# A change to a kernel

A Trainium2 kernel in raw Bass. Each change is traced through the code before it is run; then its result is given, and at the end why.

## The inputs

From the reference program:

~~~python
kernel_name = 'mk_sandwich_d1_jaxref_r8_37dac5'
~~~

The reference program's inputs, by name, type and shape:

~~~text
L0_attn_x: float32 [2, 1024, 128]
L0_attn_gamma_in: float32 [128]
L0_attn_Wq: float32 [128, 1024]
L0_attn_Wk: float32 [128, 1024]
L0_attn_Wv: float32 [128, 1024]
L0_attn_gnn_w: float32 [2, 64, 64]
L0_attn_gnn_b: float32 [2, 64]
L0_attn_lin_w: float32 [64, 64]
L0_attn_lin_b: float32 [64]
L0_attn_Wo: float32 [1024, 128]
L0_attn_gamma_out: float32 [128]
L0_ffn_wqkv: float32 [2, 128, 1536]
L0_ffn_q_scale: float32 [2, 64]
L0_ffn_k_scale: float32 [2, 64]
L0_ffn_wo: float32 [2, 512, 128]
L0_ffn_ln_g: float32 [2, 128]
L0_ffn_ln_b: float32 [2, 128]
L0_ffn_w1: float32 [2, 128, 682]
L0_ffn_b1: float32 [2, 682]
L0_ffn_w2: float32 [2, 341, 128]
L0_ffn_b2: float32 [2, 128]
~~~

## The kernel

This version passes the check below. Parts that the changes do not touch are left out, as marked.

~~~python
from contextlib import ExitStack
import numpy as np
import concourse.bass as bass
from concourse import mybir
F32 = mybir.dt.float32
F32R = mybir.dt.float32r
BF16 = mybir.dt.bfloat16
ACT = mybir.ActivationFunctionType
ALU = mybir.AluOpType
AX = mybir.AxisListType
P = 128
NB, NT, DM = 2, 1024, 128
NBLK = NT // P
HA, DH = 16, 64
# ... lines 15 to 17 left out
DEPTH = 2
# ... lines 19 to 21 left out
NH = NB * HA
NA = DEPTH * 16
NG = NA // 4
# ... lines 25 to 31 left out
    def up(self, key):
        self.n += 1
        assert self.at[key] == self.n, (key, self.at[key], self.n)
        return self.sem
# ... lines 36 to 39 left out
    def wait_ge(self, sem, value):
        if self.met.get(id(sem), 0) < value:
            self.met[id(sem)] = value
            self.e.wait_ge(sem, value)
# ... lines 44 to 46 left out
    def up(self):
        self.n += 1
        return self.sem
    def now(self):
        return self.sem, self.n
def f32(ap):
    return ap.bitcast(F32)
def program(nc, I, OUT):
    with ExitStack() as ctx:
# ... lines 56 to 59 left out
        def sem(name):
            return ctx.enter_context(nc.semaphore(name))
        def signal(name, events):
            return Signal(sem(name), list(events))
        def tile(n):
            return sb(ctx, [P, n])[:, :]
        PS = ctx.enter_context(nc.psum_tensor("PS", [P, 8 * 512], F32))
        def bank(k, n=1):
            return PS[:, k * 512:(k + n) * 512]
        x0 = sb(ctx, [P, 16, DM])
        identF = sb(ctx, [P, P])
# ... lines 71 to 133 left out
        eD = [sb1([P, 8]) for _ in range(2)]
        RT = sb1([66, NT])
        RT2 = sb1([P, NT])
        gZ = [sb1([P, 4, 8]) for _ in range(2)]
        t1 = sb1([P, 8, DH])
        t3 = sb1([P, 8, DH])
        fF = [sb1([P, 8, DH]) for _ in range(2)]
# ... lines 141 to 143 left out
        OFT = sb1([P, NT])
        w0d, ini = OFT[:, 0:P], OFT[:, P:260].rearrange("p (a n) -> p a n", a=2)
        LW, LBc, linw = OFT[0:DH, 260:388], OFT[0:DH, 388:516], OFT[0:DH, 516:580]
# ... lines 147 to 158 stand in the diff
            b1.append(own_or_v(6))
# ... lines 160 to 179 stand in the diff
        PT = tile(1536).rearrange("p (c n) -> p c n", c=3)
        xn = Y = X
# ... lines 182 to 185 left out
        for c in range(2):
            for jb in range(4 * c + 4):
                i0 = max(c * 512, jb * P)
                n = (c + 1) * 512 - i0
                tiles.append((c, jb, i0, n, off))
                off += n
        NTL = len(tiles)
        UNITS = [(7, 0), (1, 0), (3, 0), (6, 1), (5, 0), (4, 0), (0, 0), (6, 0), (2, 0), (7, 1), (5, 1), (4, 1)]
        QB, KB, VB, OB, SB, TB, FB = 0, 1, 2, 3, 4, 6, 7
# ... lines 195 to 197 left out
        def due(k, o):
            q, r = divmod(k - 6, 4)
            q -= o // 4
            return [q] if k < NA and r == o % 4 and 0 <= q < NG else []
# ... lines 202 to 208 left out
        groups = range(NG)
# ... lines 210 to 217 left out
        p_proj = signal("p_proj", halves)
        p_pv = signal("p_pv", [(t, c) for t in range(0, NH, 2) for c in range(2)])
        p_max = signal("p_max", maxes)
        p_row = signal("p_row", heads)
        p_sc = signal("p_sc", by_tile)
# ... lines 223 to 283 left out
        p_xT = signal("p_xT", groups)
        p_qk = signal("p_qk", blocks)
        p_v = signal("p_v", blocks)
# ... lines 287 to 289 left out
        p_o = signal("p_o", blocks)
        p_wo = signal("p_wo", blocks)
        p_sh = signal("p_sh", groups)
        p_hT = signal("p_hT", groups)
        gates = [(q, c) for q in range(NG - 1) for c in (1, 0, 2)] + [(NG - 1, c) for c in range(3)]
        ups = [(q, c) for q in groups for c in range(3)]
        p_gate = signal("p_gate", gates)
# ... lines 297 to 302 stand in the diff
        a_ex = signal("a_ex", cores)
        a_eT = signal("a_eT", cores)
        a_oT = signal("a_oT", blocks)
        a_sh = signal("a_sh", groups)
# ... lines 307 to 313 stand in the diff
        d_rm = signal("d_rm", blocks)
        d_rot = signal("d_rot", blocks)
# ... lines 316 to 320 left out
        d_up = signal("d_up", ups)
        d_dn = signal("d_dn", groups)
        w_tab = signal("w_tab", range(2))
        w_pw = signal("w_pw", blocks)
        w_sh = signal("w_sh", groups)
        s_out = sem("s_out")
        s_vs = [sem(f"vs{i}") for i in range(4)]
# ... lines 328 to 330 left out
        ld = {n: sem("l_" + n) for n in ("xa", "xb", "xc", "id", "wq", "wk", "gin", "wv", "w0", "wv2", "cm", "wg", "ww1",
                                         "wo", "lw", "lb", "gb", "wqkv0", "wqkv1", "gout", "tab0", "tab1", "s0", "s1", "band", "shm",
# ... lines 333 to 340 left out
        def vs_ready(a):
            i = a % 4
            return s_vs[i], 16 * sum(1 if b % 8 == 7 else 2 for b in range(i, a + 1, 4))
        def fb_before(use):
            order = [("xT", 2), ("xT", 3)]
            for q in range(NG - 1):
                order.append(("sh", q))
                if q:
                    order.append(("dn", q - 1))
                if 4 <= q + 3 < NG:
                    order.append(("xT", q + 3))
                order += [("hT", q), ("gate", q, 1), ("gate", q, 0)]
                if q < NG - 2:
                    order += [("gate", q, 2), ("up", q, 0), ("up", q, 1), ("up", q, 2)]
            order += [("hT", NG - 1), ("dn", NG - 1)]
            i = order.index(use)
            if i == 0:
# ... lines 358 to 364 stand in the diff
            e.dma_start(x0[:, 0:4, :], x_tiles[:, 0:4, :]).then_inc(ld["xa"], 16)
            e.dma_start(gam_in[:], I["L0_attn_gamma_in"].rearrange("(d a) -> d a", a=1)).then_inc(ld["gin"], 16)
            e.dma_start(x0[:, 4:8, :], x_tiles[:, 4:8, :]).then_inc(ld["xb"], 16)
            e.dma_start(identF[:], I["c_ident"]).then_inc(ld["id"], 16)
            e.dma_start(WqD[:], I["L0_attn_Wq"].rearrange("f (h d) -> f h d", h=HA)).then_inc(ld["wq"], 16)
            e.dma_start(WkD[:], I["L0_attn_Wk"].rearrange("f (h d) -> f h d", h=HA)).then_inc(ld["wk"], 16)
            e.dma_start(Wv, I["L0_attn_Wv"]).then_inc(ld["wv"], 16)
            q.wait_ge(*d_zero["w0d"])
            for t in range(2):
                e.dma_start(w0d[t * DH:(t + 1) * DH, t * DH:(t + 1) * DH], I["L0_attn_gnn_w"][0]).then_inc(ld["w0"], 16)
            e.dma_start(WV2[:, :, 0:DH], I["L0_attn_Wv"].rearrange("f (h d) -> f h d", h=HA)).then_inc(ld["wv2"], 16)
            e.dma_start(cm, I["c_causal"].rearrange("a p d -> p a d")).then_inc(ld["cm"], 16)
            for t in range(2):
                e.dma_start(gb[:, t, :], I["L0_attn_gnn_b"][t:t + 1, :].broadcast_to([P, DH])).then_inc(ld["gb"], 16)
            def part(t):
                r = t % RB
                for c in range(2):
                    sl = slice(c * 512, (c + 1) * 512)
# ... lines 383 to 395 left out
            def tables(l):
                if l == 0:
                    q.wait_ge(*w_wd[NH - 1])
                for f in range(2):
                    e.dma_start(tabl[l][:, f], I["c_rot"][f].rearrange("(k p) s d -> p k s d", p=P)).then_inc(ld[f"tab{l}"], 16)
                if l == 0:
                    q.wait_ge(*w_wr[NH - 2])
                for s, name in enumerate(("L0_ffn_q_scale", "L0_ffn_k_scale")):
                    src = I[name][l:l + 1, :]
                    e.dma_start(qks[l][:, 0, s, :], src.broadcast_to([P, DH])).then_inc(ld[f"s{l}"], 16)
                    e.dma_start(qks[l][:, 1, s, 0:32], src[:, 32:64].broadcast_to([P, 32])).then_inc(ld[f"s{l}"], 16)
                    e.dma_start(qks[l][:, 1, s, 32:64], src[:, 0:32].broadcast_to([P, 32])).then_inc(ld[f"s{l}"], 16)
            def weights(l):
                e.dma_start(wo[l], I["L0_ffn_wo"][l].rearrange("(c p) n -> p c n", p=P)).then_inc(ld[f"wo{l}"], 16)
                w = ld[f"w{l}_"]
                e.dma_start(w1[l], I["L0_ffn_w1"][l]).then_inc(w, 16)
                e.dma_start(w2[l][:, 0:2, :], I["L0_ffn_w2"][l][0:256, :].rearrange("(c p) n -> p c n", p=P)).then_inc(w, 16)
                e.dma_start(w2[l][0:85, 2, :], I["L0_ffn_w2"][l][256:HID, :]).then_inc(w, 16)
                e.dma_start(w2[l][85:86, 2, :], I["L0_ffn_b2"][l:l + 1, :]).then_inc(w, 16)
                e.dma_start(lnp[l][:, 0:1], I["L0_ffn_ln_g"][l].rearrange("(d a) -> d a", a=1)).then_inc(w, 16)
                e.dma_start(lnp[l][:, 1:2], I["L0_ffn_ln_b"][l].rearrange("(d a) -> d a", a=1)).then_inc(w, 16)
                for f in range(2):
                    for c, n in CH:
                        src = I["L0_ffn_b1"][l, f * HID + c * P:f * HID + c * P + n].rearrange("(d a) -> d a", a=1)
                        e.dma_start(b1[l][0:n, 3 * f + c:3 * f + c + 1], src).then_inc(w, 16)
# ... lines 421 to 423 left out
            e.dma_start(WG[:, 0:DH], I["c_ident"][0:66, 0:DH]).then_inc(ld["wg"], 16)
            e.dma_start(WG[0:DH, DH:P], I["L0_attn_gnn_w"][0]).then_inc(ld["wg"], 16)
            e.dma_start(WG[:, P:130], I["c_ident"][0:66, 64:66]).then_inc(ld["wg"], 16)
            for t in range(2):
                e.dma_start(WW1[t * DH:(t + 1) * DH, :], I["L0_attn_gnn_w"][1]).then_inc(ld["ww1"], 16)
            e.dma_start(WO[0:DH, :, :], I["L0_attn_Wo"].rearrange("(h e) n -> e h n", h=HA)).then_inc(ld["wo"], 16)
            e.dma_start(linw[:], I["L0_attn_lin_w"]).then_inc(ld["lw"], 16)
            e.dma_start(linb[:], I["L0_attn_lin_b"].rearrange("(d a) -> d a", a=1)).then_inc(ld["lb"], 16)
            e.dma_start(x0[:, 8:16, :], x_tiles[:, 8:16, :]).then_inc(ld["xc"], 16)
            mrow(0)
            for t in range(1, NH):
# ... lines 435 to 439 left out
                if t == 4:
                    e.dma_start(bandF, I["c_band"].rearrange("s p n -> p s n")).then_inc(ld["band"], 16)
                    e.dma_start(shm, I["c_shift"].rearrange("s p n -> p s n")).then_inc(ld["shm"], 16)
                    e.dma_start(gam_out[:], I["L0_attn_gamma_out"].rearrange("(a d) -> a d", a=1).broadcast_to([P, DM])).then_inc(ld["gout"], 16)
                if t == NH - 3:
                    tables(0)
# ... lines 446 to 456 stand in the diff
                q.wait_ge(*a_vv[a])
# ... lines 458 to 466 stand in the diff
                e.dma_start(OUT[b].rearrange("(k p) d -> p k d", p=P)[:, kb:kb + 4, :], x0[:, k0:k0 + 4, :]).then_inc(s_out, 16)
            values(0)
# ... lines 469 to 478 left out
        def tensor(e):
# ... lines 480 to 488 left out
            def values(g):
# ... lines 490 to 492 left out
                m.then_inc(p_val.up(("T", g)), 1)
            def mixed(g):
                q.wait_ge(*a_val["T", 1])
# ... lines 496 to 500 left out
            def head0(c):
# ... lines 502 to 509 left out
                m.then_inc(p_proj.up((0, c)), 1)
            def linear(g, b):
# ... lines 512 to 515 left out
                elif g < 5:
                    q.wait_ge(*d_lin["LB"])
                    q.wait_ge(ld["wo"], 16)
# ... lines 519 to 528 left out
            def proj(t, c, b):
# ... lines 530 to 542 left out
                e.matmul(bank(b), W[:, 0, :], xl[:, x0_:x1_], start=False, stop=True).then_inc(p_proj.up((t, c)), 1)
# ... lines 544 to 570 left out
            def smax(t, k):
# ... lines 572 to 582 left out
                lo, hi = c * 512, min((ib + 1) * P, (c + 1) * 512)
# ... lines 584 to 592 left out
            def scores(t, k):
# ... lines 594 to 607 left out
                e.matmul(b[:, 0:n], K2[r][:, jb * P:(jb + 1) * P], Q2[r][:, i0:i0 + n], start=False,
                         stop=True).then_inc(p_sc.up((t, k)), 1)
# ... lines 610 to 689 left out
            def xT(g, bk=FB):
                l, k0, b, kb = of(4 * g)
                q.wait_ge(*(d_nm[NH - 1] if g < 2 else fb_before(("xT", g))))
                if l == 0:
                    q.wait_ge(*(d_ln["mid", 2, k0] if b else w_ln["mid", 2, k0 + 2]))
                else:
                    q.wait_ge(*d_dn[g - 4])
                for r in range(4):
                    m = e.transpose(bank(bk)[:, r * P:(r + 1) * P], X[:, k0 + r, :], identF[:])
# ... lines 699 to 715 stand in the diff
            head0(1)
            values(0)
# ... lines 718 to 728 left out
            for k in range(4, NTL):
# ... lines 730 to 811 left out
            e.transpose(bank(7)[:, 0:P], identF[:], identF[:]).then_inc(fence[0].up(0), 1)
# ... lines 813 to 823 left out
            def scores2(a):
                if a >= NA:
                    return
                l, k, b, kb = of(a)
                q.wait_ge(*d_band[0])
                q.wait_ge(*a_qk[a, 1])
                q.wait_ge(*d_fz["KT"])
# ... lines 831 to 840 left out
            def eT(a):
                if a >= NA:
                    return
                for j in range(2):
                    q.wait_ge(*a_ex[a, j])
                    q.wait_ge(*d_en[a, j])
                    for c in range(4):
                        m = e.transpose(bank(SB + j)[:, c * P:(c + 1) * P], E[a % 2][:, 4 * j + c, :], identF[:])
                    m.then_inc(p_te.up((a, j)), 1)
            def av2(a):
                if not 0 <= a < NA:
                    return
                l, k, b, kb = of(a)
                q.wait_ge(*a_oT[a - 1])
                q.wait_ge(*vs_ready(a))
                if kb:
                    q.wait_ge(*vs_ready(a - 1))
                else:
                    q.wait_ge(*d_fz["VS"])
# ... lines 860 to 870 stand in the diff
                    return
                l = a // 16
                if a + 3 < NA:
                    q.wait_ge(*a_vv[a + 3])
# ... lines 875 to 877 left out
                q.wait_ge(ld[f"wo{l}"], 16)
                for c in range(4):
                    m = e.matmul(bank(VB)[:, 0:P], OT[:, c * P:(c + 1) * P], wo[l][:, c, :], start=(c == 0), stop=(c == 3))
                m.then_inc(p_wo.up(a), 1)
            def shift(g, b=FB):
                l, k0, bt, kb = of(4 * g)
                q.wait_ge(*(fb_before(("sh", g)) if b == FB else a_qk[NA - 1, 1]))
                q.wait_ge(ld["shm"], 16)
                q.wait_ge(*d_add[4 * g + 3])
                r0 = 0 if kb else 1
# ... lines 888 to 891 left out
            def hT(g):
                q.wait_ge(*fb_before(("hT", g)))
# ... lines 894 to 897 left out
            def gate(g, c, b=FB, free=None):
                l, n = g // 4, CH[c][1]
                q.wait_ge(*(free or fb_before(("gate", g, c))))
                q.wait_ge(*a_hf[g])
                q.wait_ge(ld[f"w{l}_"], 192)
                e.matmul(bank(b)[0:n, :], w1[l][:, HID + c * P:HID + c * P + n], HF, start=True,
                         stop=True).then_inc(p_gate.up((g, c)), 1)
            def up(g, c, b=FB, free=None):
                l, n = g // 4, CH[c][1]
                q.wait_ge(*(free or fb_before(("up", g, c))))
                e.matmul(bank(b)[0:n, :], w1[l][:, c * P:c * P + n], HF, start=True, stop=True).then_inc(p_up.up((g, c)), 1)
            def down(g, b=FB, free=None):
                l = g // 4
                q.wait_ge(*(free or fb_before(("dn", g))))
                q.wait_ge(*d_up[g, 2])
# ... lines 913 to 967 left out
        def scalar(e):
# ... lines 969 to 982 left out
            def values(g):
                q.wait_ge(*p_val["T", g])
                e.copy(WvT[:, g * 512:(g + 1) * 512], bank(6 + g)).then_inc(a_val.up(("T", g)), 1)
            def mixed(g):
                q.wait_ge(*p_val["W", g])
                e.copy(WV2[:, 8 * g:8 * g + 8, DH:P], bank(6 + g).rearrange("p (h d) -> p h d", h=8)).then_inc(a_val.up(("W", g)), 1)
            def linear(g, b):
                q.wait_ge(*p_lin[g])
                e.copy(WO[DH:P, 4 * g - 4:4 * g, :], bank(b)[DH:P].rearrange("p (h d) -> p h d", h=4)).then_inc(a_lin.up(g), 1)
            def proj(t, c, b):
                if t >= NH:
                    return
                q.wait_ge(*p_proj[t, c])
                q.wait_ge(*p_sc[t - RB, NTL - 1])
                q.wait_ge(*d_zero["ini"])
                e.activation(K1[t % RB][:, c * 512:(c + 1) * 512], bank(b), ACT.Copy, scale=qsc[:, 0:1]).then_inc(a_hi.up((t, c)), 1)
            def projv(t, c):
# ... lines 1000 to 1003 left out
                q.wait_ge(*p_pv[t, c])
                q.wait_ge(*d_zero["ini"])
                for i in range(2):
# ... lines 1007 to 1010 left out
                    e.copy(VH[r][:, ks, 0:DH], pv[:, :, i, 0:DH]).then_inc(a_v.up((u, c)), 1)
            def mrow(t):
# ... lines 1013 to 1017 left out
                e.copy(MR[:], bank(4)[0:8, 0:P]).then_inc(a_row.up(t), 1)
# ... lines 1019 to 1027 left out
            def scores(t, k):
# ... lines 1029 to 1032 left out
                q.wait_ge(*(d_el[t, k - NS] if k >= NS else d_el[t - 1, k + NTL - NS]))
                q.wait_ge(*p_hop[t - 1, k])
                q.wait_ge(*(d_sm if jb >= 4 * c else p_sc)[t, k])
                e.activation(Es[:, k % NS, 0:n], b[:, 0:n], ACT.Exp).then_inc(a_es.up((t, k)), 1)
                e.activation(Eh[:, o:o + n], b[:, 0:n], ACT.Exp).then_inc(a_eh.up((t, k)), 1)
            def av(t, c):
# ... lines 1039 to 1042 left out
                e.copy(RT[:, c * 512:(c + 1) * 512], bank(4)[0:66, :]).then_inc(a_rt.up((t, c)), 1)
            def feats(t, c):
# ... lines 1045 to 1052 left out
                e.copy(F2[:, ks, 0:DH], fF[u][:, ks, :]).then_inc(a_f2.up((t, c)), 1)
            def share(t, c):
# ... lines 1055 to 1059 left out
                e.copy(G2[:, ks, 0:DH], gf[:, ks, :]).then_inc(a_g2.up((t, c)), 1)
            def hopend(t, c):
# ... lines 1062 to 1065 left out
                e.copy(RT2[:, c * 512:(c + 1) * 512], bank(5)).then_inc(a_rt2.up((t, c)), 1)
# ... lines 1067 to 1072 left out
            def tailT(t, c):
                if t < 0:
                    return
                q.wait_ge(*p_tT[t, c])
                q.wait_ge(*p_y[t - 1, 1])
                e.copy(OFT[:, c * 512:(c + 1) * 512], bank(6 + c)).then_inc(a_oft.up((t, c)), 1)
# ... lines 1079 to 1089 stand in the diff
                e.activation(sq, bank(QB, 2), ACT.Square).then_inc(a_sq.up(a), 1)
            q.wait_ge(*w_half[0])
            e.activation(fsc[:, 0:1], half[:, 0:1], ACT.Exp)
# ... lines 1093 to 1105 left out
            for t in range(NH + 2):
                exp_table(t)
                if t == NH:
                    xT(0, 0)
                    xT(1, 1)
# ... lines 1111 to 1115 left out
                scores(t, 2)
                scores(t, 3)
# ... lines 1118 to 1123 stand in the diff
                scores(t, 5)
                scores(t, 6)
# ... lines 1126 to 1151 left out
            e.copy(fsc[:, 0:1], identF[:, 0:1]).then_inc(fence[2].up(0), 1)
            for f in fence:
                q.wait_ge(*f[0])
# ... lines 1155 to 1164 stand in the diff
                l, k, b, kb = of(a)
                q.wait_ge(*p_tr[a, i])
                q.wait_ge(*(p_s[a - 15, 1] if i else p_s[a - 2, 1]))
                dst = KT[b][:, :, DH + kb * P:DH + (kb + 1) * P] if i else QT[a % 2]
                e.copy(dst, bank(TB).rearrange("p (c n) -> p c n", c=4)).then_inc(a_qk.up((a, i)), 1)
            def exps(a):
# ... lines 1171 to 1173 left out
                for j in range(2):
# ... lines 1175 to 1177 left out
                    for c in range(4):
                        n = 4 * j + c
                        m = e.activation(E[u][:, n, :], bank(SB + j)[:, c * P:(c + 1) * P], ACT.Exp, bias=nmx[u][:, n:n + 1],
                                         scale=sc8[w][:, n:n + 1], accum_out=Z[u][:, n:n + 1])
                    m.then_inc(a_ex.up((a, j)), 1)
            def eT(a):
                if a >= NA:
                    return
                for j in range(2):
                    q.wait_ge(*p_te[a, j])
                    q.wait_ge(*p_o[a - 2])
                    e.copy(ET[a % 2][:, 4 * j:4 * j + 4, :],
                           bank(SB + j).rearrange("p (c n) -> p c n", c=4)).then_inc(a_eT.up((a, j)), 1)
            def outT(a):
                if not 0 <= a < NA:
                    return
                q.wait_ge(*p_o[a])
                q.wait_ge(*p_wo[a - 1])
                e.copy(OT, bank(OB)).then_inc(a_oT.up(a), 1)
            def shift(g, b=FB):
                q.wait_ge(*p_sh[g])
                q.wait_ge(*p_hT[g - 1])
                e.copy(H[:, :, 64:P], bank(b)[:, 0:256].rearrange("p (r d) -> p r d", r=4)).then_inc(a_sh.up(g), 1)
            def hT(g):
# ... lines 1202 to 1204 left out
                q.wait_ge(ld[f"w{l}_"], 192)
                e.activation(HF, bank(FB), ACT.Identity, bias=lnp[l][:, 1:2], scale=lnp[l][:, 0:1]).then_inc(a_hf.up(g), 1)
            def gate(g, c, b=FB):
                l, n = g // 4, CH[c][1]
                q.wait_ge(*p_gate[g, c])
                q.wait_ge(*d_up[g - 1, 2])
                e.activation(GP[0:n, c, :], bank(b)[0:n, :], ACT.Identity, bias=b1[l][0:n, 3 + c:4 + c]).then_inc(a_gate.up((g, c)), 1)
            def gelu(g):
                n = CH[2][1]
                q.wait_ge(*a_gate[g, 2])
# ... lines 1215 to 1221 left out
            for k in range(NA + 1):
                if k in (3, 6):
                    xT(1 + k // 3)
                for g in due(k, 0):
                    shift(g)
                exps(k)
                for g in due(k, 2):
                    gate(g, 2)
                for g in due(k, 1):
# ... lines 1231 to 1236 stand in the diff
                outT(k - 1)
                for g in due(k, 1):
                    gate(g, 1)
# ... lines 1240 to 1243 left out
                for g in due(k, 4):
                    if g + 4 < NG:
                        xT(g + 4)
                for g in due(k, 1):
                    gate(g, 0)
            shift(7, 6)
            gate(6, 2, 2)
            gelu(6)
            hT(7)
            for c in range(3):
                gate(7, c, c)
            gelu(7)
        def gpsimd(e):
            q = Queue(e)
            own = Steps(sem("s_pool"))
            def power(key, a, z):
                q.wait_ge(*d_var[key])
                e.tensor_tensor(rs[:, a:z], rs[:, a:z], half[:, a:z], ALU.pow).then_inc(w_rs.up(key), 1)
            def normed(key, dst, src, a, z):
                power(key, a, z)
                q.wait_ge(*w_rs[key])
                for k in range(a, z):
                    m = e.tensor_scalar(dst[:, k, :], src[:, k, :], mv[:, k, 0:1], rs[:, k:k + 1], ALU.subtract, ALU.mult)
                m.then_inc(w_ln.up(key), 1)
# ... lines 1268 to 1276 left out
            def widen(t):
# ... lines 1278 to 1280 left out
                if t == 0:
                    for i, (W, name) in enumerate(((WkD, "wk"), (WqD, "wq"))):
                        q.wait_ge(ld[name], 16)
                        src = W[:, 0:1, :].broadcast_to([P, 2, DH])
                        hi, lo = [twins[:, i, s, :].rearrange("p (a d) -> p a d", a=2) for s in range(2)]
                        e.tensor_copy(hi, src).then_inc(own.up(), 1)
# ... lines 1287 to 1294 left out
                if t >= 2:
                    q.wait_ge(*p_proj[t - 2, 1])
# ... lines 1297 to 1303 left out
            def widen_v(t):
# ... lines 1305 to 1309 left out
                q.wait_ge(*p_pv[t - 2, 1])
                e.tensor_copy(WR[:, 0], src).then_inc(own.up(), 1)
                q.wait_ge(*own.now())
                e.tensor_tensor(WR[:, 1], src, WR[:, 0].bitcast(F32), ALU.subtract).then_inc(w_wr.up(t), 1)
# ... lines 1314 to 1343 left out
            def part(l, f, s):
                q.wait_ge(ld[f"tab{l}"], 32)
                q.wait_ge(ld[f"s{l}"], 96)
                tb = tabl[l][:, f, :, s, :]
# ... lines 1348 to 1353 stand in the diff
                e.tensor_tensor(ss[w], ss[w], half[:], ALU.pow).then_inc(w_pw.up(a), 1)
            e.memset(half[:], -0.5).then_inc(w_half.up(0), 1)
# ... lines 1356 to 1362 left out
            for t in range(NH + 2):
# ... lines 1364 to 1368 left out
                if 18 <= t < 30:
                    onward(2 * ((t - 18) % 4), (t - 18) // 4)
# ... lines 1371 to 1376 stand in the diff
                feats(t, 1)
            squares(0)
# ... lines 1379 to 1387 left out
            for k in range(NA + 1):
# ... lines 1389 to 1393 left out
                for g in due(k, 0):
                    shift(g)
                for g in due(k, 0):
# ... lines 1397 to 1402 stand in the diff
            power(("h", 7), 0, 4)
            power(("out", 5), 4, 8)
            power(("out", 6), 8, 12)
            power(("out", 7), 12, 16)
        def vector(e):
            q = Queue(e)
            own = Steps(sem("s_dve"))
            def ln_stats(key, src, a, z, twice=False):
# ... lines 1411 to 1418 left out
                e.tensor_scalar(rs[:, a:z], mv[:, a:z, 1], 1.0 + EPS if twice else 1.0, EPS * EPS if twice else EPS,
                                ALU.mult, ALU.add).then_inc(d_var.up(key), 1)
            def ln_apply(key, dst, src, a, z):
                q.wait_ge(*w_rs[key])
                for k in range(a, z):
                    m = e.tensor_scalar(dst[:, k, :], src[:, k, :], mv[:, k, 0:1], rs[:, k:k + 1], ALU.subtract, ALU.mult)
                m.then_inc(d_ln.up(key), 1)
            def turn(g, b):
# ... lines 1427 to 1429 left out
                e.scalar_tensor_tensor(xl[:, sl], bank(b), gam_in[:, 0:1], f32(xh[:, sl]), ALU.mult,
                                       ALU.subtract).then_inc(d_turn.up(g), 1)
# ... lines 1432 to 1445 left out
            def head0(c):
# ... lines 1447 to 1450 left out
                e.scalar_tensor_tensor(Q1[0][64:P, sl], bank(4 + c)[64:P, :], 0.125, f32(Q1[0][64:P, sl]), ALU.mult,
                                       ALU.subtract).then_inc(d_low.up((0, c)), 1)
            def lower(t, c, b):
# ... lines 1454 to 1457 left out
                q.wait_ge(*p_sc[t - RB, NTL - 1])
                e.scalar_tensor_tensor(Q1[r][:, sl], bank(b), qsc[:, 0:1], f32(K1[r][:, sl]), ALU.mult,
                                       ALU.subtract).then_inc(d_low.up((t, c)), 1)
            def projv(t, c):
# ... lines 1462 to 1467 left out
                for i in range(2):
                    u, r = t + i, (t + i) % RV
                    q.wait_ge(*d_pre[u - RV, 1])
                    e.tensor_tensor(VL[r][:, ks, 0:DH], pv[:, :, i, 0:DH], f32(VH[r][:, ks, 0:DH]), ALU.subtract).then_inc(d_vl.up((u, c)), 1)
                    e.tensor_tensor(vB[r][:, ks, :], pv[:, :, i, 0:DH], gb[:, 0:1, :].broadcast_to([P, 4, DH]), ALU.add).then_inc(d_vb.up((u, c)), 1)
            def smax(t, k):
# ... lines 1474 to 1477 left out
                lo, hi = c * 512, min((ib + 1) * P, (c + 1) * 512)
# ... lines 1479 to 1492 left out
            def acausal(t, k):
# ... lines 1494 to 1496 left out
                q.wait_ge(*p_sc[t, k])
                s = bank(2 + k % 2)[:, 0:P]
                e.tensor_tensor(s, s, cm[:, 1, :], ALU.add).then_inc(d_sm.up((t, k)), 1)
            def scores(t, k):
# ... lines 1501 to 1510 left out
                e.tensor_tensor(El[:, o:o + n], Es[:, k % NS, 0:n], f32(Eh[:, o:o + n]), ALU.subtract).then_inc(d_el.up((t, k)), 1)
            def graph1(t, c):
# ... lines 1513 to 1526 left out
                e.tensor_tensor(two(g[:, 1, ks]), z, ed, ALU.subtract).then_inc(d_ze.up((t, c)), 1)
                e.scalar_tensor_tensor(two(g[:, 3, ks]), z, 2.0, ed, ALU.mult, ALU.subtract).then_inc(own.up(), 1)
# ... lines 1529 to 1546 left out
            def feats(t, c):
# ... lines 1548 to 1551 left out
                e.tensor_tensor(F2[:, ks, DH:P], fF[t % 2][:, ks, :], f32(F2[:, ks, 0:DH]), ALU.subtract).then_inc(d_f2.up((t, c)), 1)
            def share(t, c):
# ... lines 1554 to 1558 left out
                e.tensor_tensor(G2[:, ks, DH:P], gf[:, ks, :], f32(G2[:, ks, 0:DH]), ALU.subtract).then_inc(d_gl.up((t, c)), 1)
# ... lines 1560 to 1582 left out
            def onward_rest(k0, s, n):
                key, z = ("mid", s, k0), k0 + n
                if s == 0:
                    q.wait_ge(ld["gout"], 16)
                ln_apply(key, Y, x0 if s == 2 else Y, k0, z)
                if s == 0:
                    q.wait_ge(*d_ln[key])
                    e.tensor_tensor(Y[:, k0:z, :], Y[:, k0:z, :], gam_out[:].unsqueeze(1).broadcast_to([P, n, DM]), ALU.mult).then_inc(own.up(), 1)
                    gammas[k0] = own.now()
# ... lines 1592 to 1597 stand in the diff
                q.wait_ge(*d_sc8[a - 3])
                e.tensor_reduce(ss[w], sq.rearrange("p (s d) -> p s d", d=DH), AX.X, ALU.add).then_inc(d_ss.up(a), 1)
                q.wait_ge(*d_ss[a])
                e.tensor_scalar(ss[w], ss[w], 1e-24, None, ALU.max).then_inc(d_s2.up(a), 1)
            def rotate(a):
                l, k, b, kb = of(a)
                u = a % 2
                pv = bank(QB, 2).rearrange("p (s h d) -> p s h d", s=2, d=DH)
# ... lines 1606 to 1611 left out
                e.tensor_tensor(r4, pv, tabl[l][:, 0, kb, :, :].unsqueeze(2).broadcast_to([P, 2, 8, DH]), ALU.mult)
                for hf in range(2):
                    m = e.tensor_tensor(t4[:, :, :, 32 * hf:32 * hf + 32], pv[:, :, :, 32 - 32 * hf:64 - 32 * hf],
                                        tabl[l][:, 1, kb, :, 32 * hf:32 * hf + 32].unsqueeze(2).broadcast_to([P, 2, 8, 32]), ALU.mult)
# ... lines 1616 to 1644 left out
            e.tensor_copy(identR[:], identF[:]).then_inc(d_ident.up("R"), 1)
            e.tensor_copy(identB[:], identF[:]).then_inc(d_ident.up("B"), 1)
# ... lines 1647 to 1651 left out
                projv(0, c)
            for k in range(4, NTL):
# ... lines 1654 to 1662 stand in the diff
                    squares(0)
                    rotate(0)
# ... lines 1665 to 1681 left out
                smax(t + 1, 3)
                scores(t, 4)
# ... lines 1684 to 1689 stand in the diff
                    ln_stats(("in", 4 + 2 * t), x0, 4 + 2 * t, 6 + 2 * t, True)
                if 18 <= t < 30:
# ... lines 1692 to 1722 left out
            e.tensor_copy(fsc[:, 2:3], identF[:, 0:1]).then_inc(fence[1].up(0), 1)
# ... lines 1724 to 1736 left out
            def softmax(a):
# ... lines 1738 to 1740 left out
                for j in range(2):
# ... lines 1742 to 1748 left out
                    e.tensor_tensor(nmx[u][:, n4], nmx[u][:, n4], sc8[w][:, n4], ALU.mult).then_inc(d_mn.up((a, j)), 1)
# ... lines 1750 to 1760 left out
            def add(a):
                if not 0 <= a < NA:
                    return
                l, k, b, kb = of(a)
                q.wait_ge(*p_wo[a])
                q.wait_ge(*p_xT[a // 4])
                if l:
                    q.wait_ge(*d_dn[a // 4 - 4])
                e.tensor_tensor(X[:, k, :], X[:, k, :], bank(VB)[:, 0:P], ALU.add).then_inc(d_add.up(a), 1)
            def norm(g):
                q.wait_ge(*a_sh[g])
# ... lines 1772 to 1774 left out
            def up(g, c, b=FB):
                l, n = g // 4, CH[c][1]
                q.wait_ge(*p_up[g, c])
                q.wait_ge(*a_ge[g])
                q.wait_ge(*p_dn[g - 1])
                q.wait_ge(*d_fz["PT"])
                q.wait_ge(ld[f"w{l}_"], 192)
                e.scalar_tensor_tensor(PT[0:n, c, :], bank(b)[0:n, :], b1[l][0:n, c:c + 1], GP[0:n, c, :],
                                       ALU.add, ALU.mult).then_inc(d_up.up((g, c)), 1)
            def down(g, b=FB):
                k0 = of(4 * g)[1]
                q.wait_ge(*p_dn[g])
                q.wait_ge(*p_sh[min(g + 1, NG - 1)])
                q.wait_ge(*d_add[4 * g + 3])
                e.tensor_tensor(X[:, k0:k0 + 4, :], X[:, k0:k0 + 4, :], bank(b).rearrange("p (r d) -> p r d", r=4),
                                ALU.add).then_inc(d_dn.up(g), 1)
            def finish(g):
                k0 = of(4 * g)[1]
                q.wait_ge(*d_dn[g])
                ln_stats(("out", g), X, k0, k0 + 4)
# ... lines 1795 to 1801 stand in the diff
            e.memset(VS[0:64, 0, :], 0.0).then_inc(d_fz.up("VS"), 1)
            e.memset(PT[64:P, 2, :], 1.0).then_inc(d_fz.up("PT"), 1)
            norms(0)
            squares(1)
            rotate(1)
            for k in range(NA + 1):
# ... lines 1808 to 1813 stand in the diff
                normalise(k)
                for g in due(k, 4):
# ... lines 1816 to 1818 left out
                for g in due(k, 3):
# ... lines 1820 to 1822 left out
                for g in due(k, 2):
                    up(g, 0)
                for g in due(k, 3):
                    up(g, 2)
                if k == 26:
                    finish(4)
# ... lines 1829 to 1834 stand in the diff
            finish(5)
            down(6, 3)
# ... lines 1837 to 1847 left out
def constants():
# ... lines 1849 to 1851 left out
    causal[1] = causal[0].T
# ... lines 1853 to 1874 left out
def kernel(**inputs):
# ... lines 1876 to 1880 left out
    I = {k: nc.dram_tensor("in_" + k, a.shape, mybir.dt.from_np(a.dtype), kind="ExternalInput").ap() for k, a in arrays.items()}
# ... lines 1882 to 1885 left out
~~~

## The check

Each version is built for the chip and then run in the instruction-level simulator with its race detector on. The run must end, and the outputs must be finite and agree with the reference within bounds. A version can fail by a data race, a semaphore race, a deadlock, NaN or inf, wrong values, a read of memory that it has not written, or a refusal by the build. The simulator fills memory that was never written with NaN and refuses most reads of bytes that still belong to an earlier tile.

## Change 1, to the kernel above

~~~diff
--- before.py
+++ after.py
@@ -147,12 +147,13 @@
         first.close()
         from_v = carve(area_v)
         HT0, qr0, tm, sq = (tile(n) for n in (NT + 2, 1024, 1024, 1024))
-        tile(2)
-        wqkv0 = tile(1536)
-        wqkv, wo, w1, w2, b1, lnp, qks, tabl = [], [], [], [], [], [], [], []
+        wqkv = tile(1536)
+        Wh = tile(1536).bitcast(F32R)
+        HT1 = tile(NT + 2)
+        HTh, HTl = [[T[:, 513 * i:513 * i + 513].bitcast(F32R) for i in range(2)] for T in (HT0, HT1)]
+        wo, w1, w2, b1, lnp, qks, tabl = [], [], [], [], [], [], []
         for l in range(DEPTH):
             own_or_v = tile if l else from_v
-            wqkv.append(tile(1536) if l else wqkv0)
             wo.append(own_or_v(512).rearrange("p (c n) -> p c n", c=4))
             w1.append(own_or_v(2 * HID))
             w2.append(own_or_v(384).rearrange("p (c n) -> p c n", c=3))
@@ -160,20 +161,20 @@
             lnp.append(own_or_v(2))
             qks.append(own_or_v(4 * DH).rearrange("p (f s d) -> p f s d", f=2, s=2))
             tabl.append((tile(4 * 512) if l else area_qk).rearrange("p (f k s d) -> p f k s d", f=2, k=8, s=2))
-        HT = [HT0, tile(NT + 2)]
+        OT = tile(512)
+        sc8 = [tile(8) for _ in range(3)]
+        Wl = tile(1536).bitcast(F32R)
         KT = [tile(4 * (NT + DH)).rearrange("p (c n) -> p c n", c=4) for _ in range(NB)]
         QT = [tile(512).rearrange("p (c n) -> p c n", c=4) for _ in range(2)]
-        V = tile(8 * 512).rearrange("p (k n) -> p k n", k=8)
+        V = tile(4 * 512).rearrange("p (k n) -> p k n", k=4)
         VS = tile(8 * 512).rearrange("p (k n) -> p k n", k=8)
         qr = [qr0, tile(1024)]
         ss = [tile(16) for _ in range(3)]
-        sc8 = [tile(8) for _ in range(3)]
         nmx = [tile(8) for _ in range(2)]
         Z = [tile(8) for _ in range(2)]
         rZ = [tile(8) for _ in range(2)]
         E = [tile(1024).rearrange("p (h n) -> p h n", h=8) for _ in range(2)]
         ET = [tile(1024).rearrange("p (h n) -> p h n", h=8) for _ in range(2)]
-        OT = tile(512)
         H = tile(512).rearrange("p (k d) -> p k d", k=4)
         HF = tile(512)
         GP = tile(1536).rearrange("p (c n) -> p c n", c=3)
@@ -297,6 +298,10 @@
         p_up = signal("p_up", ups)
         p_dn = signal("p_dn", groups)
         a_xT = signal("a_xT", groups)
+        d_xl = signal("d_xl", groups)
+        thirds = [(l, i) for l in range(DEPTH) for i in range(3)]
+        a_w = signal("a_w", thirds)
+        w_w = signal("w_w", thirds)
         a_sq = signal("a_sq", blocks)
         a_vv = signal("a_vv", blocks)
         a_qk = signal("a_qk", [(a, i) for a in blocks for i in range(2)])
@@ -307,7 +312,7 @@
         a_hf = signal("a_hf", groups)
         a_gate = signal("a_gate", gates)
         a_ge = signal("a_ge", groups)
-        d_fz = signal("d_fz", ["HT0", "HT1", "KT", "VS", "PT"])
+        d_fz = signal("d_fz", ["KT", "VS", "PT"])
         d_band = signal("d_band", [0])
         d_ss = signal("d_ss", blocks)
         d_s2 = signal("d_s2", blocks)
@@ -358,7 +363,7 @@
                 return fence[0][0]
             kind, *key = order[i - 1]
             key = tuple(key) if len(key) > 1 else key[0]
-            return {"xT": a_xT, "sh": a_sh, "dn": d_dn, "hT": a_hf, "gate": a_gate, "up": d_up}[kind][key]
+            return {"xT": d_xl, "sh": a_sh, "dn": d_dn, "hT": a_hf, "gate": a_gate, "up": d_up}[kind][key]
         def sync(e):
             q = Queue(e)
             x_tiles = I["L0_attn_x"].rearrange("b (k p) d -> p (b k) d", p=P)
@@ -446,11 +451,12 @@
                 if t == NH - 2:
                     weights(0)
             q.wait_ge(*p_sc[NH - 2, NTL - 1])
-            e.dma_start(wqkv0, I["L0_ffn_wqkv"][0]).then_inc(ld["wqkv0"], 16)
+            e.dma_start(wqkv, I["L0_ffn_wqkv"][0]).then_inc(ld["wqkv0"], 16)
             for f in fence:
                 q.wait_ge(*f[0])
             tables(1)
-            e.dma_start(wqkv[1], I["L0_ffn_wqkv"][1]).then_inc(ld["wqkv1"], 16)
+            q.wait_ge(*w_w[0, 2])
+            e.dma_start(wqkv, I["L0_ffn_wqkv"][1]).then_inc(ld["wqkv1"], 16)
             weights(1)
             def values(a):
                 l, k, b, kb = of(a)
@@ -458,9 +464,9 @@
                 q.wait_ge(*p_o[a - 7])
                 q.wait_ge(*d_fz["VS"])
                 q.wait_ge(*p_o[a - 3])
-                e.dma_start(VS[64:P, kb, :], V[0:64, kb, :]).then_inc(s_vs[a % 4], 16)
+                e.dma_start(VS[64:P, kb, :], V[0:64, a % 4, :]).then_inc(s_vs[a % 4], 16)
                 if kb < 7:
-                    e.dma_start(VS[0:64, kb + 1, :], V[64:P, kb, :]).then_inc(s_vs[a % 4], 16)
+                    e.dma_start(VS[0:64, kb + 1, :], V[64:P, a % 4, :]).then_inc(s_vs[a % 4], 16)
             def finish(g):
                 l, k0, b, kb = of(4 * g)
                 q.wait_ge(*d_res["out", g])
@@ -699,17 +705,23 @@
                 m.then_inc(p_xT.up(g), 1)
             def qkv(a):
                 l, k, b, kb = of(a)
-                q.wait_ge(*a_xT[a // 4 if a else 1])
-                q.wait_ge(ld[f"wqkv{l}"], 16)
+                g, r = divmod(a, 4)
+                q.wait_ge(*d_xl[g if a else 1])
                 q.wait_ge(*(d_rm[a - 1] if a else a_eh[NH - 1, NTL - 2]))
-                tok = HT[b][:, kb * P:(kb + 1) * P]
-                e.matmul(bank(QB), tok, wqkv[l][:, 0:512], start=True, stop=True)
-                e.matmul(bank(KB), tok, wqkv[l][:, 512:1024], start=True, stop=True).then_inc(p_qk.up(a), 1)
+                hi, lo = HTh[g % 2][:, r * P:(r + 1) * P], HTl[g % 2][:, r * P:(r + 1) * P]
+                def product(b, i):
+                    cols = slice(512 * i, 512 * i + 512)
+                    q.wait_ge(*w_w[l, i])
+                    e.matmul(bank(b), hi, Wh[:, cols], start=True, stop=False)
+                    e.matmul(bank(b), hi, Wl[:, cols], start=False, stop=False)
+                    return e.matmul(bank(b), lo, Wh[:, cols], start=False, stop=True)
+                product(QB, 0)
+                product(KB, 1).then_inc(p_qk.up(a), 1)
                 if a >= 4:
                     q.wait_ge(*d_add[a - 4])
                 elif a:
                     q.wait_ge(*a_vv[a - 1])
-                e.matmul(bank(VB), tok, wqkv[l][:, 1024:1536], start=True, stop=True).then_inc(p_v.up(a), 1)
+                product(VB, 2).then_inc(p_v.up(a), 1)
             turn(0, 0)
             turn(1, 1)
             head0(0)
@@ -860,11 +872,11 @@
                 q.wait_ge(*a_vv[a])
                 q.wait_ge(*a_eT[a, 1])
                 for c in range(4):
-                    for w, v in enumerate((VS, V)):
+                    for w, v in enumerate((VS[:, kb, :], V[:, a % 4, :])):
                         for j in range(2):
                             h = 2 * c + j
                             m = e.matmul(bank(OB)[64 * j:64 * j + 64, c * P + 64 * w:c * P + 64 * w + 64],
-                                         v[:, kb, h * DH:(h + 1) * DH], ET[a % 2][:, 4 * j + c, 64 * w:64 * w + 64], start=True, stop=True)
+                                         v[:, h * DH:(h + 1) * DH], ET[a % 2][:, 4 * j + c, 64 * w:64 * w + 64], start=True, stop=True)
                 m.then_inc(p_o.up(a), 1)
             def proj2(a):
                 if not 0 <= a < NA:
@@ -1079,11 +1091,20 @@
             def xT(g, bk=FB):
                 l, k0, b, kb = of(4 * g)
                 q.wait_ge(*p_xT[g])
-                if g >= 4:
-                    q.wait_ge(*p_v[4 * g - 16 + min(4, 7 - kb)])
-                q.wait_ge(*d_fz[f"HT{b}"])
-                e.copy(HT[b][0:64, kb * P:kb * P + 512], bank(bk)[0:64, :])
-                e.copy(HT[b][64:P, kb * P + 1:kb * P + 513], bank(bk)[64:P, :]).then_inc(a_xT.up(g), 1)
+                if g >= 2:
+                    q.wait_ge(*p_v[4 * g - 5])
+                    q.wait_ge(*d_xl[g - 1])
+                else:
+                    q.wait_ge(*p_proj[NH - 1, 1])
+                    q.wait_ge(*p_pv[NH - 2, 1])
+                e.copy(HTh[g % 2][0:64, 0:512], bank(bk)[0:64, :])
+                e.copy(HTh[g % 2][64:P, 1:513], bank(bk)[64:P, :]).then_inc(a_xT.up(g), 1)
+            def apart_hi(l):
+                q.wait_ge(ld[f"wqkv{l}"], 16)
+                q.wait_ge(*(p_v[15] if l else p_sc[NH - 1, NTL - 1]))
+                for i in range(3):
+                    cols = slice(512 * i, 512 * i + 512)
+                    e.copy(Wh[:, cols], wqkv[:, cols]).then_inc(a_w.up((l, i)), 1)
             def square(a):
                 q.wait_ge(*p_qk[a])
                 q.wait_ge(*d_ss[a - 1])
@@ -1118,6 +1139,8 @@
                 if t == 0:
                     linear(1, 6)
                 tailT(t - 2, 1)
+                if t == NH:
+                    apart_hi(0)
                 scores(t, 4)
                 if t == 0:
                     linear(2, 7)
@@ -1155,10 +1178,10 @@
             def values2(a):
                 l, k, b, kb = of(a)
                 q.wait_ge(*p_v[a])
-                q.wait_ge(*p_o[a - 8])
-                if a >= 8:
-                    q.wait_ge(*vs_ready(a - 8))
-                e.copy(V[:, kb, :], bank(VB)).then_inc(a_vv.up(a), 1)
+                q.wait_ge(*p_o[a - 4])
+                if a >= 4:
+                    q.wait_ge(*vs_ready(a - 4))
+                e.copy(V[:, a % 4, :], bank(VB)).then_inc(a_vv.up(a), 1)
             def qkT(a, i):
                 if a >= NA:
                     return
@@ -1231,6 +1254,8 @@
                     hT(g)
                 if k + 2 < NA:
                     square(k + 2)
+                if k == 13:
+                    apart_hi(1)
                 for g in due(k, 2):
                     gelu(g)
                 qkT(k + 1, 0)
@@ -1348,6 +1373,11 @@
                 m = e.tensor_tensor(tb, tb, qks[l][:, f, s:s + 1, :].broadcast_to([P, 8, DH]), ALU.mult)
                 if f and s:
                     m.then_inc(w_tab.up(l), 1)
+            def split(l):
+                for i in range(3):
+                    cols = slice(512 * i, 512 * i + 512)
+                    q.wait_ge(*a_w[l, i])
+                    e.tensor_tensor(Wl[:, cols], wqkv[:, cols], f32(Wh[:, cols]), ALU.subtract).then_inc(w_w.up((l, i)), 1)
             def squares(a):
                 w = a % 3
                 q.wait_ge(*d_s2[a])
@@ -1371,6 +1401,8 @@
                 graph1(t, 0)
                 feats(t, 0)
                 graph2b(t - 1)
+                if t == NH:
+                    split(0)
                 graph1(t, 1)
                 widen(t + 3)
                 widen_v(t + 2)
@@ -1397,6 +1429,8 @@
                     power(("h", g), 0, 4)
                 if k + 2 < NA:
                     squares(k + 2)
+                if k == 13:
+                    split(1)
                 if k == 26:
                     power(("out", 4), 0, 4)
             shift(7)
@@ -1592,6 +1626,20 @@
                 elif s == 1:
                     q.wait_ge(*d_ln[key])
                     e.tensor_tensor(x0[:, k0:z, :], x0[:, k0:z, :], Y[:, k0:z, :], ALU.add).then_inc(d_res.up(("mid", k0)), 1)
+            def low(g, bk=FB):
+                hi, lo = HTh[g % 2], HTl[g % 2]
+                q.wait_ge(*a_xT[g])
+                q.wait_ge(*p_sc[NH - 1, NTL - 1])
+                if g >= 2:
+                    q.wait_ge(*p_v[4 * g - 5])
+                if g % 2:
+                    for T in (HTh, HTl):
+                        e.tensor_copy(T[1][64:P, 0:1], f32(T[0][64:P, 512:513]))
+                else:
+                    for T in (HTh, HTl):
+                        e.tensor_copy(T[0][64:P, 0:1], identF[64:P, 0:1])
+                e.tensor_tensor(lo[0:64, 0:512], bank(bk)[0:64, :], f32(hi[0:64, 0:512]), ALU.subtract)
+                e.tensor_tensor(lo[64:P, 1:513], bank(bk)[64:P, :], f32(hi[64:P, 1:513]), ALU.subtract).then_inc(d_xl.up(g), 1)
             def squares(a):
                 w = a % 3
                 q.wait_ge(*a_sq[a])
@@ -1654,9 +1702,6 @@
                 smax(0, k)
             for t in range(NH + 2):
                 if t == NH:
-                    q.wait_ge(*p_proj[NH - 1, 1])
-                    q.wait_ge(*p_pv[NH - 2, 1])
-                    e.memset(HT[0][64:P, 0:1], 0.0).then_inc(d_fz.up("HT0"), 1)
                     q.wait_ge(ld["band"], 16)
                     e.tensor_copy(band[:], bandF).then_inc(d_band.up(0), 1)
                 if t == NH + 1:
@@ -1684,6 +1729,9 @@
                 smax(t + 1, 4)
                 tail(t - 2, 0)
                 tail(t - 2, 1)
+                if t == NH:
+                    low(0, 0)
+                    low(1, 1)
                 smax(t + 1, 5)
                 if 2 <= t < 6:
                     q.wait_ge(*ld_x[(4 + 2 * t) // 4])
@@ -1795,7 +1843,6 @@
                 ln_apply(("out", g), X, X, k0, k0 + 4)
                 q.wait_ge(*d_ln["out", g])
                 e.tensor_tensor(x0[:, k0:k0 + 4, :], x0[:, k0:k0 + 4, :], X[:, k0:k0 + 4, :], ALU.add).then_inc(d_res.up(("out", g)), 1)
-            e.memset(HT[1][64:P, 0:1], 0.0).then_inc(d_fz.up("HT1"), 1)
             for kt in KT:
                 m = e.memset(kt[:, :, 0:DH], 0.0)
             m.then_inc(d_fz.up("KT"), 1)
@@ -1808,6 +1855,8 @@
                 if k < 6:
                     onward_stats(8 + 4 * (k // 3), k % 3, 4)
                 softmax(k)
+                if k in (3, 6):
+                    low(1 + k // 3)
                 norms(k + 1)
                 for g in due(k, 0):
                     norm(g)
@@ -1829,6 +1878,9 @@
                 if k < 6:
                     onward_rest(8 + 4 * (k // 3), k % 3, 4)
                 add(k - 1)
+                for g in due(k, 4):
+                    if g + 4 < NG:
+                        low(g + 4)
             norm(7)
             for c in range(3):
                 up(6, c, 3 + c)
~~~

### Trace

1. Hunks in order.
 - Layout: `tile(2)` and the per-layer `wqkv` go. One `wqkv` of 1536, `Wh`, `Wl` and `HT1` come. HT0 and HT1 are each cut into two 513-wide slots, `HTh` and `HTl`. `V` shrinks from 8 to 4 slots, and `OT` and `sc8` move earlier.
 - Signals: `d_xl`, `a_w` and `w_w` come; `d_fz` loses HT0 and HT1.
 - `fb_before`: "xT" now maps to `d_xl`.
 - sync: the second `wqkv` load waits `w_w[0, 2]`; values use `V[.., a % 4]`.
 - tensor: `qkv` becomes three products per bank (QB 0, KB 1, VB 2); `av2` reads V slot a%4.
 - scalar: `xT` writes `HTh`, `apart_hi` comes, `values2` waits for a-4.
 - gpsimd: `split` writes `Wl`.
 - vector: two HT memsets go, and `low` comes at t==NH, at k=3 and 6, and in due(k,4).

2. Layout. Offsets in floats from HT0, by the sizes alone: wqkv 4098..5634, Wh 5634..7170, HT1 7170..8196. The layer-1 tiles follow, then OT, sc8 and Wl. V gives back 2048, one wqkv copy gives back 1536, and Wh plus Wl take 3072, so the total falls by about 514 floats per partition and space is no issue. Which first-phase tiles lie under Wh, Wl and HT1 is in left-out lines. The printed guards are `p_sc[NH - 1, NTL - 1]` in `apart_hi(0)` and in `low`, and `a_w` before `Wl`. Nothing printed contradicts them.

3. Is the shared `wqkv` overwritten too early? Layer 0: scalar copies it to Wh (a_w), and gpsimd reads it again in `split(0)` and raises `w_w`. `w_w[0, 2]` follows `a_w[0, 2]`, so the sync wait covers both readers. Layer 1: `apart_hi(1)` waits `ld["wqkv1"]` and `p_v[15]`. The last layer-0 products precede p_v[15] in TensorE order, so Wh and Wl are free. `split(1)` waits `a_w[1, i]`. This closes.

4. Can k=13 hang? Scalar waits p_v[15]. `square(15)` just before it needs p_qk[15], and the V product needs `d_add[11]`, which vector raises in `add(k - 1)` at k=12. `qkv(16)` needs w_w[1, i], which depends on those copies and the DMA. No cycle shows.

5. V with four slots. `values2(a)` waits p_o[a-4], the last TensorE reader of slot a%4, and `vs_ready(a - 4)`, the DMAs that read it. For a=4 that is block 0. `vs_ready(0)` is 32, the total of both of its DMAs. For a=7 the previous user is 3, also two DMAs. The reader `V[:, a % 4, :]` waits `a_vv[a]`. This closes.

6. HTh reuse. Group g uses slot g%2, last read by group g-2, whose final block is 4g-5: p_v[3] for g=2, p_v[7] for g=3, p_v[27] for g=8-equivalent bounds, never exceeded, since g ends at 7.
 Correction to that last figure: for the last group, g=7, the wait is p_v[23], block 23 of group 5, which is right. The extra `d_xl[g - 1]` wait protects column 512 of slot 0, which `low(g - 1)` reads when g-1 is odd.

7. Who fills column 0 of partitions 64..127? For an even g (batch start) it is copied from `identF[64:P, 0:1]`, which is zero there. For an odd g it is column 512 of slot 0, in both the high and low parts. This gives each block its one-token shift, and `hi` for r=0..3 spans columns 0..511. The values are right.

8. Are the banks safe? `xT(0, 0)` and `xT(1, 1)` fill banks 0 and 1. Scalar reads them, then `low` waits `a_xT[g]` and reads them. `qkv(0)` waits `d_xl[1]`, the later count, before writing banks 0 and 1. In FB the next use waits `d_xl` through `fb_before`. Each instruction has one PSUM input, and partition starts match. This closes.

9. Deadlock through FB: at k=10 scalar runs `xT(4)` and vector runs `low(4)` after `add(9)`. The next FB user, hT(1), waits d_xl[4]. A cycle would need TensorE to queue hT(1) ahead of proj2(9). That TensorE loop is left out, so nothing printed establishes one. Scalar's `outT(k - 1)` stands before its `xT(g + 4)`, which agrees with an acyclic order.

10. Vector against itself in `low`. At t==NH the calls are `low(0, 0)` then `low(1, 1)`.
 - low(0) ends with `e.tensor_tensor(lo[64:P, 1:513], ...).then_inc(d_xl.up(g), 1)`. This writes HTl[0][64:128, 1:513], column 512 included.
 - low(1) copies `f32(T[0][64:P, 512:513])`, first with T=HTh, then with T=HTl. The second copy reads HTl[0][64:128, 512], written by low(0)'s last instruction.
 Does any wait lie between them that implies d_xl[0]? low(1) waits `a_xT[1]`, `p_sc[NH - 1, NTL - 1]` (already met) and, as g<2, no p_v.

11. Does `a_xT[1]` imply d_xl[0] transitively? Scalar's `xT(1, 1)` takes the else branch: `p_proj[NH - 1, 1]` and `p_pv[NH - 2, 1]`, plus p_xT[1]. TensorE's `xT(1)` waits `d_nm[NH - 1]` and `w_ln["mid", 2, k0 + 2]`. None of these waits names low(0)'s increment, and scalar traces xT(0) and xT(1) back to back before low(0) need have finished. So the read-after-write is ordered only by VectorE program order.

12. Is program order enough? The Trainium skill's VectorE page says the drain does not make a same-engine read-after-write safe, and that a tail of a tile just written was seen stale without a semaphore. It also reports that one intervening DVE op removed the staleness, and here the HTh copy intervenes. That is a timing observation, not an ordering. The kernel itself waits on its own engine for such reads: `q.wait_ge(*d_ss[a])` between the reduce and the max, and `q.wait_ge(*d_ln[key])` before the multiply. A detector that needs those waits finds none here.

13. Do later odd groups have the same gap? g=3: scalar's `xT(3)` waits `d_xl[2]`, and low(3) waits `a_xT[3]`, so low(2) is complete. The same holds for g=5 and 7. Only g=1 is bare. Within one `low`, the column-0 copies and the 1:513 writes are disjoint.

14. Weighing. Weight reuse, V slots, banks and values close. The first fault on printed lines is the unordered read of HTl[0][64:128, 512] by low(1) after low(0)'s write, met at t==NH on every schedule. The remaining doubt is whether the intervening op satisfies the detector, along with the unseen overlays. The forecast is a data race.

Verdict before the run: it fails with a data race (chance of passing: 32 in 100).

### Result

The version failed with a data race.

~~~text
RaceCondition: Single-core race (core 0)
READ(t81) without proper synchronization with prior op WRITE(t81) which is DVE instruction #2632, but this READ is only synchronized with DVE instructions through #2625.
Prior Instruction I-15570 : DVE TensorTensor out=[dt.float32r@t81_set+65665:[[1026, 64], [1, 512]]] in=[dt.float32@PS_set+262144:[[4096, 64], [1, 512]], dt.float32@t75_set+65665:[[1026, 64], [1, 512]]] op=AluOpType.subtract  update:S[d_xl]++1
Current Instruction I-15573 : DVE TensorCopy out=[dt.float32r@t81_set+66177:[[1026, 64], [1, 1]]] in=[dt.float32@t81_set+66176:[[1026, 64], [1, 1]]] 
~~~

## Trying a fix

Steps 10 to 12 found this: I-15570 is `low(0)`'s last subtract, written from 65665, and I-15573 is `low(1)`'s second copy, reading 66176, column 512. Synchronization reaches only #2625, not #2632. The repair needs a wait for `d_xl[g - 1]` before the odd-group copies.

~~~diff
--- before.py
+++ after.py
@@ -1634,4 +1634,5 @@
                     q.wait_ge(*p_v[4 * g - 5])
                 if g % 2:
+                    q.wait_ge(*d_xl[g - 1])
                     for T in (HTh, HTl):
                         e.tensor_copy(T[1][64:P, 0:1], f32(T[0][64:P, 512:513]))
~~~

The awaited increment sits on the very subtract that writes column 512, and VectorE issues it earlier, so the wait orders the read and cannot deadlock. No count or space changes. For groups 3, 5 and 7 the increment is already implied by `a_xT[g]`. The remaining risk is a second fault hidden behind this one, in the overlays under `Wh`, `Wl` and `HT1` or in the precision of the split products. Chance of passing: 80 in 100.

The patched version passed the check.

The run confirms that the missing wait was the fault, and the hidden second fault that the forecast feared did not show; the patched version was not run on a chip. The patch cures the race and gives up no part of the change. For g=1 it also holds the `HTh` copy behind `low(0)`, although only the `HTl` copy needs that. For g=3, 5 and 7 the order was already there.

## Why change 1 failed

A VectorE instruction that reads what an earlier VectorE instruction wrote needs a wait that implies the writer's completion, direct or through another engine, or an explicit drain; program order does not supply it. The rule comes from the message, and the Trainium skill's VectorE page agrees. Before the change scalar's `xT` wrote one continuous `HT[b]`, shifted column included, and VectorE only cleared column 0, so no VectorE instruction carried a column between slots.

Harm on a chip is unclear, as the intervening copy may hide the stale read without any guarantee.

The trace in hindsight. The forecast of a data race was right, and steps 10 to 12 decided it. The 514 floats of step 2 recount: 8196 removed, 7682 added. The result settles the doubt of step 14: the intervening copy does not satisfy the detector. The run of the patched version reported no fault from the unseen overlays of step 2 or the left-out TensorE loop of step 9, which the trace could not close from printed lines. Step 13 holds: later odd groups get the order through scalar's `q.wait_ge(*d_xl[g - 1])`, so the added wait matters only for g=1.

To carry over. When a new helper is called twice in a row on one engine and the second call reads anything that the first wrote, such as a boundary column, look for a wait on the first call's increment or one that implies it. Check the first calls separately if another engine's branch supplies that order only for later groups.
